# Dummy warm-up matmuls for TensorE before the transpose, attention-core and expert phases

A Trainium2 kernel in raw Bass, reviewed for correctness before it was run.

## The reference

~~~python
import numpy as np
import jax
import jax.numpy as jnp
def _softmax(x, axis=-1):
    return jax.nn.softmax(x, axis=axis)
def _gelu(x):
    return jax.nn.gelu(x, approximate=True)
def _silu(x):
    return jax.nn.silu(x)
def _sigmoid(x):
    return jax.nn.sigmoid(x)
def _layernorm(x, axis=-1, eps=1e-05):
    m = jnp.mean(x, axis=axis, keepdims=True)
    v = jnp.var(x, axis=axis, keepdims=True)
    return (x - m) / jnp.sqrt(v + eps)
def _scatter_add(tgt, idx, src, axis=0):
    return tgt.at[idx].add(src)
def _segment_sum(src, seg, n):
    return jax.ops.segment_sum(src, seg, n)
kernel_name = 'mk_hybrid_d1_jaxref_r8_30f164'
def setup_inputs(seed: int=0):
    np.random.seed(seed)
    _w = jnp.asarray
    def _L0_attn_a_setup():
        import jax, jax.numpy as jnp
        import numpy as np
        B, S, D = (4, 256, 128)
        key = jax.random.key(seed)
        k1, k2, k3, k4 = jax.random.split(key, 4)
        x = jax.random.normal(k1, (B, S, D), dtype=jnp.float32)
        Qw = jax.random.normal(k2, (D, D), dtype=jnp.float32) / 40
        Kw = jax.random.normal(k3, (D, D), dtype=jnp.float32) / 40
        Vw = jax.random.normal(k4, (D, D), dtype=jnp.float32) / 40
        return {'x': x, 'Qw': Qw, 'Kw': Kw, 'Vw': Vw}
    _L0_attn_a_in = _L0_attn_a_setup()
    def _L0_attn_b_setup():
        import jax, jax.numpy as jnp
        import numpy as np
        B, T, D = (2, 256, 128)
        H = 16
        HD = D // H
        DL = 64
        NR = 64
        EPS = 1.1920929e-07
        def _rms_norm(x, w):
            ms = jnp.mean(jnp.square(x), axis=-1, keepdims=True)
            return x * jax.lax.rsqrt(ms + EPS) * w
        key = jax.random.key(seed)
        ks = jax.random.split(key, 10)
        s = 0.02
        return {'x': jax.random.normal(ks[0], (B, T, D), dtype=jnp.float32), 'W_DQ': jax.random.normal(ks[1], (DL, HD), dtype=jnp.float32) * s, 'W_UQ': jax.random.normal(ks[2], (HD, DL), dtype=jnp.float32) * s, 'W_DKV': jax.random.normal(ks[3], (2 * DL, HD), dtype=jnp.float32) * s, 'W_UKV': jax.random.normal(ks[4], (2 * HD, 2 * DL), dtype=jnp.float32) * s, 'W_QR': jax.random.normal(ks[5], (NR, HD), dtype=jnp.float32) * s, 'W_KR': jax.random.normal(ks[6], (NR, HD), dtype=jnp.float32) * s, 'W_O': jax.random.normal(ks[7], (HD, HD), dtype=jnp.float32) * s, 'q_norm_w': jnp.ones((HD,), dtype=jnp.float32), 'k_norm_w': jnp.ones((HD,), dtype=jnp.float32)}
    _L0_attn_b_in = _L0_attn_b_setup()
    def _L0_ffn_setup():
        import jax, jax.numpy as jnp
        import numpy as np
        B, S, H, NH, E, F = (4, 128, 128, 16, 8, 512)
        D = H // NH
        EPS = 1e-05
        def _layernorm(x, g, b):
            mu = jnp.mean(x, axis=-1, keepdims=True)
            var = jnp.var(x, axis=-1, keepdims=True)
            return (x - mu) * jax.lax.rsqrt(var + EPS) * g + b
        key = jax.random.key(seed)
        ks = jax.random.split(key, 16)
        s = 0.02
        return {'x': jax.random.normal(ks[0], (B, S, H), jnp.float32), 'ln1_g': jnp.ones((H,), jnp.float32), 'ln1_b': jnp.zeros((H,), jnp.float32), 'ln2_g': jnp.ones((H,), jnp.float32), 'ln2_b': jnp.zeros((H,), jnp.float32), 'wq': jax.random.normal(ks[1], (H, H), jnp.float32) * s, 'bq': jnp.zeros((H,), jnp.float32), 'wk': jax.random.normal(ks[2], (H, H), jnp.float32) * s, 'bk': jnp.zeros((H,), jnp.float32), 'wv': jax.random.normal(ks[3], (H, H), jnp.float32) * s, 'bv': jnp.zeros((H,), jnp.float32), 'wo': jax.random.normal(ks[4], (H, H), jnp.float32) * s, 'bo': jnp.zeros((H,), jnp.float32), 'gate_w': jax.random.normal(ks[5], (H, E), jnp.float32) * s, 'gate_b': jnp.zeros((E,), jnp.float32), 'w1': jax.random.normal(ks[6], (E, H, F), jnp.float32) * s, 'b1': jnp.zeros((E, F), jnp.float32), 'w2': jax.random.normal(ks[7], (E, F, H), jnp.float32) * s, 'b2': jnp.zeros((E, H), jnp.float32)}
    _L0_ffn_in = _L0_ffn_setup()
    _d = {'L0_attn_a_x': _L0_attn_a_in['x'], 'L0_attn_a_Qw': _L0_attn_a_in['Qw'], 'L0_attn_a_Kw': _L0_attn_a_in['Kw'], 'L0_attn_a_Vw': _L0_attn_a_in['Vw'], 'L0_attn_b_W_DQ': _L0_attn_b_in['W_DQ'], 'L0_attn_b_W_UQ': _L0_attn_b_in['W_UQ'], 'L0_attn_b_W_DKV': _L0_attn_b_in['W_DKV'], 'L0_attn_b_W_UKV': _L0_attn_b_in['W_UKV'], 'L0_attn_b_W_QR': _L0_attn_b_in['W_QR'], 'L0_attn_b_W_KR': _L0_attn_b_in['W_KR'], 'L0_attn_b_W_O': _L0_attn_b_in['W_O'], 'L0_attn_b_q_norm_w': _L0_attn_b_in['q_norm_w'], 'L0_attn_b_k_norm_w': _L0_attn_b_in['k_norm_w'], 'L0_ffn_ln1_g': _L0_ffn_in['ln1_g'], 'L0_ffn_ln1_b': _L0_ffn_in['ln1_b'], 'L0_ffn_ln2_g': _L0_ffn_in['ln2_g'], 'L0_ffn_ln2_b': _L0_ffn_in['ln2_b'], 'L0_ffn_wq': _L0_ffn_in['wq'], 'L0_ffn_bq': _L0_ffn_in['bq'], 'L0_ffn_wk': _L0_ffn_in['wk'], 'L0_ffn_bk': _L0_ffn_in['bk'], 'L0_ffn_wv': _L0_ffn_in['wv'], 'L0_ffn_bv': _L0_ffn_in['bv'], 'L0_ffn_wo': _L0_ffn_in['wo'], 'L0_ffn_bo': _L0_ffn_in['bo'], 'L0_ffn_gate_w': _L0_ffn_in['gate_w'], 'L0_ffn_gate_b': _L0_ffn_in['gate_b'], 'L0_ffn_w1': _L0_ffn_in['w1'], 'L0_ffn_b1': _L0_ffn_in['b1'], 'L0_ffn_w2': _L0_ffn_in['w2'], 'L0_ffn_b2': _L0_ffn_in['b2']}
    _x0 = _d['L0_attn_a_x']
    _d['L0_attn_a_x'] = jax.random.normal(jax.random.fold_in(jax.random.key(seed), 1), (8, 256, 128), dtype=_x0.dtype)
    del _x0
    return _d
def reference(L0_attn_a_x, L0_attn_a_Qw, L0_attn_a_Kw, L0_attn_a_Vw, L0_attn_b_W_DQ, L0_attn_b_W_UQ, L0_attn_b_W_DKV, L0_attn_b_W_UKV, L0_attn_b_W_QR, L0_attn_b_W_KR, L0_attn_b_W_O, L0_attn_b_q_norm_w, L0_attn_b_k_norm_w, L0_ffn_ln1_g, L0_ffn_ln1_b, L0_ffn_ln2_g, L0_ffn_ln2_b, L0_ffn_wq, L0_ffn_bq, L0_ffn_wk, L0_ffn_bk, L0_ffn_wv, L0_ffn_bv, L0_ffn_wo, L0_ffn_bo, L0_ffn_gate_w, L0_ffn_gate_b, L0_ffn_w1, L0_ffn_b1, L0_ffn_w2, L0_ffn_b2):
    def _L0_attn_a_ref(x, Qw, Kw, Vw):
        import jax, jax.numpy as jnp
        import numpy as np
        B, S, D = (4, 256, 128)
        Q = x @ Qw
        K = x @ Kw
        V = x @ Vw
        d = x.shape[-1]
        S_len = x.shape[-2]
        mask = jnp.where(jnp.tril(jnp.ones((S_len, S_len), dtype=x.dtype)) == 0, -jnp.inf, 0.0).astype(x.dtype)
        scores = jnp.einsum('bqd,bkd->bqk', Q, K) / jnp.sqrt(jnp.asarray(d, x.dtype))
        scores = scores + mask
        attn = jax.nn.softmax(scores, axis=-1)
        return jnp.einsum('bqk,bkd->bqd', attn, V)
    def _L0_attn_b_ref(x, W_DQ, W_UQ, W_DKV, W_UKV, W_QR, W_KR, W_O, q_norm_w, k_norm_w):
        import jax, jax.numpy as jnp
        import numpy as np
        B, T, D = (2, 256, 128)
        H = 16
        HD = D // H
        DL = 64
        NR = 64
        EPS = 1.1920929e-07
        def _rms_norm(x, w):
            ms = jnp.mean(jnp.square(x), axis=-1, keepdims=True)
            return x * jax.lax.rsqrt(ms + EPS) * w
        b, t, d = x.shape
        scale = HD ** (-0.5)
        xh = x.reshape(b, t, H, HD).transpose(0, 2, 1, 3)
        c_q = jnp.einsum('bhtd,ld->bhtl', xh, W_DQ)
        q_c = jnp.einsum('bhtl,dl->bhtd', c_q, W_UQ)
        q_c_norm = _rms_norm(q_c, q_norm_w)
        q_r = jnp.einsum('bhtd,rd->bhtr', q_c_norm, W_QR)
        q = jnp.concatenate([q_c_norm, q_r], axis=-1)
        c_kv = jnp.einsum('bhtd,ld->bhtl', xh, W_DKV)
        kv = jnp.einsum('bhtl,dl->bhtd', c_kv, W_UKV)
        k_c, v_c = (kv[..., :HD], kv[..., HD:])
        k_c_norm = _rms_norm(k_c, k_norm_w)
        k_r = jnp.einsum('bhtd,rd->bhtr', xh, W_KR)
        k = jnp.concatenate([k_c_norm, k_r], axis=-1)
        scores = jnp.einsum('bhqd,bhkd->bhqk', q, k) * scale
        causal = jnp.triu(jnp.full((t, t), -jnp.inf, dtype=scores.dtype), k=1)
        attn = jax.nn.softmax(scores + causal, axis=-1)
        ctx = jnp.einsum('bhqk,bhkd->bhqd', attn, v_c)
        out = jnp.einsum('bhtd,od->bhto', ctx, W_O)
        return out.transpose(0, 2, 1, 3).reshape(b, t, d)
    def _L0_ffn_ref(x, ln1_g, ln1_b, ln2_g, ln2_b, wq, bq, wk, bk, wv, bv, wo, bo, gate_w, gate_b, w1, b1, w2, b2):
        import jax, jax.numpy as jnp
        import numpy as np
        B, S, H, NH, E, F = (4, 128, 128, 16, 8, 512)
        D = H // NH
        EPS = 1e-05
        def _layernorm(x, g, b):
            mu = jnp.mean(x, axis=-1, keepdims=True)
            var = jnp.var(x, axis=-1, keepdims=True)
            return (x - mu) * jax.lax.rsqrt(var + EPS) * g + b
        b, s, h = x.shape
        hn = _layernorm(x, ln1_g, ln1_b)
        q = (hn @ wq + bq).reshape(b, s, NH, D).transpose(0, 2, 1, 3)
        k = (hn @ wk + bk).reshape(b, s, NH, D).transpose(0, 2, 1, 3)
        v = (hn @ wv + bv).reshape(b, s, NH, D).transpose(0, 2, 1, 3)
        scores = jnp.einsum('bhqd,bhkd->bhqk', q, k) / jnp.sqrt(jnp.float32(D))
        attn = jax.nn.softmax(scores, axis=-1)
        o = jnp.einsum('bhqk,bhkd->bhqd', attn, v)
        o = o.transpose(0, 2, 1, 3).reshape(b, s, h)
        x = x + (o @ wo + bo)
        hn2 = _layernorm(x, ln2_g, ln2_b).reshape(-1, h)
        logits = hn2 @ gate_w + gate_b
        idx = jnp.argmax(logits, axis=-1)
        mid = jax.nn.relu(jnp.einsum('th,ehf->etf', hn2, w1) + b1[:, None, :])
        y = jnp.einsum('etf,efh->eth', mid, w2) + b2[:, None, :]
        moe = y[idx, jnp.arange(hn2.shape[0])]
        return x + moe.reshape(b, s, h)
    x = L0_attn_a_x
    x = x + _L0_attn_a_ref(_layernorm(x, axis=-1), L0_attn_a_Qw, L0_attn_a_Kw, L0_attn_a_Vw)
    x = x + _L0_ffn_ref(_layernorm(x, axis=-1), L0_ffn_ln1_g, L0_ffn_ln1_b, L0_ffn_ln2_g, L0_ffn_ln2_b, L0_ffn_wq, L0_ffn_bq, L0_ffn_wk, L0_ffn_bk, L0_ffn_wv, L0_ffn_bv, L0_ffn_wo, L0_ffn_bo, L0_ffn_gate_w, L0_ffn_gate_b, L0_ffn_w1, L0_ffn_b1, L0_ffn_w2, L0_ffn_b2)
    x = x + _L0_attn_b_ref(_layernorm(x, axis=-1), L0_attn_b_W_DQ, L0_attn_b_W_UQ, L0_attn_b_W_DKV, L0_attn_b_W_UKV, L0_attn_b_W_QR, L0_attn_b_W_KR, L0_attn_b_W_O, L0_attn_b_q_norm_w, L0_attn_b_k_norm_w)
    x = x + _L0_ffn_ref(_layernorm(x, axis=-1), L0_ffn_ln1_g, L0_ffn_ln1_b, L0_ffn_ln2_g, L0_ffn_ln2_b, L0_ffn_wq, L0_ffn_bq, L0_ffn_wk, L0_ffn_bk, L0_ffn_wv, L0_ffn_bv, L0_ffn_wo, L0_ffn_bo, L0_ffn_gate_w, L0_ffn_gate_b, L0_ffn_w1, L0_ffn_b1, L0_ffn_w2, L0_ffn_b2)
    return x
_drawn_inputs = setup_inputs
def setup_inputs(seed=0):
    import zlib
    import numpy as np
    out = dict(_drawn_inputs(seed))
    spreads = {'L0_attn_b_q_norm_w': (1.0, 0.6),
     'L0_attn_b_k_norm_w': (1.0, 0.6),
     'L0_ffn_ln1_g': (1.0, 0.6),
     'L0_ffn_ln1_b': (0.0, 0.8),
     'L0_ffn_ln2_g': (1.0, 0.2),
     'L0_ffn_ln2_b': (0.0, 0.1),
     'L0_ffn_bq': (0.0, 0.8),
     'L0_ffn_bk': (0.0, 0.8),
     'L0_ffn_bv': (0.0, 0.306),
     'L0_ffn_bo': (0.0, 0.1),
     'L0_ffn_gate_b': (0.0, 0.1),
     'L0_ffn_b1': (0.0, 0.315),
     'L0_ffn_b2': (0.0, 0.1)}
    factors = {'L0_attn_a_Qw': 8.0,
     'L0_attn_a_Kw': 8.0,
     'L0_attn_b_W_DQ': 8.0,
     'L0_attn_b_W_UQ': 8.0,
     'L0_attn_b_W_DKV': 8.0,
     'L0_attn_b_W_UKV': 8.0,
     'L0_attn_b_W_QR': 8.0,
     'L0_attn_b_W_KR': 8.0,
     'L0_attn_b_W_O': 8.0,
     'L0_ffn_wq': 8.0,
     'L0_ffn_wk': 8.0,
     'L0_ffn_wv': 4.876}
    for name, (base, spread) in spreads.items():
        noise = np.random.default_rng([zlib.crc32(name.encode()), seed]).standard_normal(out[name].shape)
        drawn = base * np.exp(spread * noise) if base else spread * noise
        out[name] = jnp.asarray(drawn.astype(out[name].dtype))
    for name, factor in factors.items():
        out[name] = (out[name] * factor).astype(out[name].dtype)
    return out
~~~

## The kernel before

This version passed the check below.

Parts that the change does not touch are left out, as marked.

~~~python
from contextlib import ExitStack
import concourse.bass as bass
from concourse import mybir
F32 = mybir.dt.float32
BF16 = mybir.dt.bfloat16
I32 = mybir.dt.int32
ALU = mybir.AluOpType
ACT = mybir.ActivationFunctionType
AX_X = mybir.AxisListType.X
P = 128
B, S = 8, 256
T = B * S
NT = T // P
CH = 512
NC = T // CH
H, DH = 16, 8
E, F = 8, 512
FC = F // P
NR = NT + E - 1
ROWS = 9 * DH
AUG = ROWS + 2
ROW = P + 1
SLOTS = 3
SLOT = H * S
LN_EPS = 1e-5
RMS_EPS = 1.1920929e-07
NEG = -1e30
HEAD_SCALE = DH ** -0.5
PB = P * S
QPARTS = 5
def at_least(eng, sem, count):
    if isinstance(count, int) and count <= 0:
        return
    eng.wait_ge(sem, count)
def hybrid_block_kernel(nc, a, out):
    ctx = ExitStack()
    with ctx:
        ctx.enter_context(nc.allow_non_contiguous_dma("small weights are laid out on load"))
        def sb(name, shape, dt=F32):
            return ctx.enter_context(nc.sbuf_tensor(name, shape, dt))
        def sems(prefix, names):
            each = {n: ctx.enter_context(nc.semaphore(prefix + "_" + n)) for n in names.split()}
            return each
        q_parts = nc.dram_tensor("q_parts", (B, QPARTS, P * S), BF16, kind="Internal")
        k_parts = nc.dram_tensor("k_parts", (B, 3, P * S), BF16, kind="Internal")
        routed_x = [nc.dram_tensor(f"routed_x{i}", (NR * P, ROW), F32, kind="Internal") for i in range(2)]
        moe_out = nc.dram_tensor("moe_out", (T + NR * P, P), F32, kind="Internal")
        X = sb("X", [P, T])
        HAT = sb("HAT", [P, NT * ROW])
        U = sb("U", [P, T])
        V = sb("V", [P, T])
        XT = sb("XT", [P, T])
        QP = sb("QP", [P, 3 * T], BF16)
        KP = sb("KP", [P, 3 * T], BF16)
        QS = sb("QS", [P, SLOTS * SLOT], BF16)
        KS = sb("KS", [P, SLOTS * SLOT], BF16)
        VP = sb("VP", [P, 2 * H * 32])
        PR = sb("PR", [P, 8 * CH])
        OT = sb("OT", [P, S])
        RC = sb("RC", [P, S])
        RES = sb("RES", [P, 2 * CH])
        MN = sb("MN", [P, 2 * 2 * 8])
        MHI = sb("MHI", [8, 2 * S], BF16)
        MLO = sb("MLO", [8, 2 * S], BF16)
# ... lines 65 to 69 left out
        WN = RES[:, 0:2 * P]
        WQ, WK, WV, WO = (sb(n, [P, P]) for n in ("WQ", "WK", "WV", "WO"))
        GW = sb("GW", [P, E])
        GBR = sb("GBR", [P, E])
        BVR = sb("BVR", [P, P])
        BOR = sb("BOR", [P, P])
        COLS = sb("COLS", [P, 8])
        BQ, BK, G1, BE1, G2, BE2, QNW, KNW = (COLS[:, i:i + 1] for i in range(8))
        EPS = sb("EPS", [P, 2])
        TABLE = sb("TABLE", [P, 1])
        BDQK = sb("BDQK", [P, 2 * P])
        BDQ, BDK = BDQK[:, 0:P], BDQK[:, P:2 * P]
        BDG, BDV, BDO = (sb(n, [P, P]) for n in ("BDG", "BDV", "BDO"))
        SMALL = sb("SMALL", [P, 64])
        IDF = sb("IDF", [P, P])
        IDB = sb("IDB", [P, P], BF16)
        MSK = sb("MSK", [P, 2 * P], BF16)
        MSKT = sb("MSKT", [P, P], BF16)
        TRI = sb("TRI", [P, P], BF16)
        ONB = sb("ONB", [P, P], BF16)
        SELN = [sb(f"SELN{g}", [P, P]) for g in range(2)]
        SELD = [sb(f"SELD{g}", [P, P]) for g in range(2)]
        BLK = sb("BLK", [P, P])
        BLKP = sb("BLKP", [P, P])
        REV = sb("REV", [P, E])
        J128 = sb("J128", [P, NT])
        I24 = sb("I24", [P, NR])
        ST = sb("ST", [P, NT * 6])
        tok = {n: sb("t_" + n, [P, NT]) for n in ("a", "b", "mean", "var", "std", "rstd", "c", "rt", "nm", "rs")}
        R = {n: RES[:, i * P:(i + 1) * P] for i, n in enumerate(("lg", "eq", "hot", "cnt", "s0", "s1", "slot"))}
        HOTB = sb("HOTB", [P, NT * E], BF16)
        RT_ = {n: sb("r_" + n, [P, E]) for n in ("n", "m0", "m1", "base")}
        TOP = sb("TOP", [P, NT])
        SLF = sb("SLF", [P, NT])
        SLOTI = sb("SLOTI", [P, NT], I32)
        CMP = RC[:, 0:NR * E]
        EXF = sb("EXF", [P, NR])
        EXI = sb("EXI", [P, NR], I32)
        IDS = sb("IDS", [P, NR], I32)
        bank = [ctx.enter_context(nc.psum_tensor(f"bank{i}", [P, CH], F32)) for i in range(8)]
        QT = QS[:, 0:2 * T].bitcast(F32)
        KT = QS[:, 2 * T:4 * T].bitcast(F32)
        PA = PR[:, 0:2 * S]
        PT = PR[:, 2 * S:4 * S]
        SQ, TOK = ([PR[:, o + i * CH:o + (i + 1) * CH] for i in range(n)] for o, n in ((0, 2), (2 * CH, 3)))
        MS, SD, INV = ([PR[:, 7 * CH + o + i * 64:7 * CH + o + (i + 1) * 64] for i in range(2)] for o in (0, P, 2 * P))
        KW, KK = PR[:, 5 * CH:6 * CH], PR[:, 6 * CH:7 * CH]
        TWS = V
        XS = [PR[:, i * ROW:(i + 1) * ROW] for i in range(4)]
        XST, YS, W1S, MIDT = ([PR[:, 4 * ROW + o + i * w:4 * ROW + o + (i + 1) * w] for i in range(n)]
                              for o, w, n in ((0, P, 2), (2 * P, P, 4), (6 * P, F, 2), (14 * P, F, 2)))
        FILL = QP[:, 0:2 * NR * ROW].bitcast(F32)
        GATH = XT
        RAW = [RES[:, g * S:(g + 1) * S] for g in range(2)]
# ... lines 124 to 127 left out
        norm_names = "var std hat xt_ps xt "
        parts_names = " qa ka r2 q_done parts0 parts1 parts2 parts3"
        pa = sems("a", norm_names + "q_ps k_ps v_ps q_ev k_ev v_ev scored maxed exped pt_ps pt o_ps done")
        core_names = ("qk_in0 qk_in1 qk_ready scored maxed m_t m_hi m_lo shift0 shift1 st exped pv v_padded raw0 raw1 selected "
                      "inverted normed projected added")
        ffn_names = ("v_var v_std v_hat v_xt_ps v_xt logits hot prefix slots experts "
                     "xs0 xs1 xs2 xs3 x_t x_tb w1 up mid ids relu down y xu back0 back1 back2 back3 done")
        s_pre = sems("p", norm_names + "var2 std2 q_ps k_ps v_ps v_ev u0 qk_ps sq ms sd scaled turned g_ps kw kk" + parts_names)
        s_core = sems("c", core_names)
        s_post = sems("e", ffn_names)
        routed = [sems(f"rows{i}", "scattered out0 out1 out2 out3") for i in range(2)]
        prep = sems("prep", "repeated product blocks")
        FFN, ATTN_B = "ffn", "attention b"
        LAYERS = (FFN, ATTN_B, FFN)
        EARLY = 12
        s_out = ctx.enter_context(nc.semaphore("s_out"))
# ... lines 144 to 176 left out
            dve_then(dve, dve.tensor_tensor(mean, me, mo, ALU.add))
            dve.tensor_scalar(mean, mean, 0.5, None, ALU.mult)
            dve_then(dve, dve.tensor_tensor(ta, ta, ta, ALU.mult))
            dve_then(dve, dve.scalar_tensor_tensor(out=var, in0=ta, scalar=float(P // 4), in1=tb,
                                                   op0=ALU.mult, op1=ALU.add))
            dve.tensor_scalar(var, var, 1.0 / P, None, ALU.mult).then_inc(s["var"], 1)
            dve.wait_ge(s["std"], 1)
            rstd = tok["rstd"][:, :]
            dve_then(dve, dve.reciprocal(rstd, tok["std"][:, :]))
            scale = rstd
            if twice:
                dve_then(dve, dve.tensor_tensor(ta, var, rstd, ALU.mult))
                dve.tensor_tensor(ta, ta, rstd, ALU.mult).then_inc(s["var2"], 1)
                dve.wait_ge(s["std2"], 1)
                dve_then(dve, dve.reciprocal(tb, tok["c"][:, :]))
                scale = tok["rt"][:, :]
                dve_then(dve, dve.tensor_tensor(scale, tb, rstd, ALU.mult))
            for t in range(NT):
                dve.tensor_scalar(hat_(t), tile_(src, t), mean[:, t:t + 1], scale[:, t:t + 1],
                                  ALU.subtract, ALU.mult).then_inc(s["hat"], 1)
        def ln_act(act, s, twice):
            act.activation(TABLE[:, :], EPS[:, 0:1], ACT.Sqrt)
            act.wait_ge(s["var"], 1)
            act.activation(tok["std"][:, :], tok["var"][:, :], ACT.Sqrt, bias=EPS[:, 0:1]).then_inc(s["std"], 1)
            if twice:
                act.wait_ge(s["var2"], 1)
                act.activation(tok["c"][:, :], tok["a"][:, :], ACT.Sqrt, bias=EPS[:, 0:1]).then_inc(s["std2"], 1)
        def transpose_pe(pe, s):
            for c in range(NC):
                pe.wait_ge(s["hat"], 4 * c + 4)
                for i in range(4):
                    last = pe.transpose(bank[c][:, i * P:(i + 1) * P], hat_(4 * c + i), IDF[:, :])
                last.then_inc(s["xt_ps"], 1)
        def transpose_act(act, s, gain=None, bias=None):
            for c in range(NC):
                act.wait_ge(s["xt_ps"], c + 1)
                dst = XT[:, c * CH:(c + 1) * CH]
                if gain is None:
                    act.activation(dst, bank[c][:, :], ACT.Copy).then_inc(s["xt"], 1)
                else:
                    act.activation(dst, bank[c][:, :], ACT.Identity, scale=gain, bias=bias).then_inc(s["xt"], 1)
        def attn_a_pe(pe):
            s = pa
            transpose_pe(pe, s)
            for c in range(NC):
                pe.wait_ge(s["xt"], c + 1)
                xc = XT[:, c * CH:(c + 1) * CH]
                if c == 0:
                    pe.wait_ge(ld["wa"], 48)
                if c >= 2:
                    pe.wait_ge(s["q_ev"], c - 1)
                    pe.wait_ge(s["k_ev"], c - 1)
                pe.matmul(bank[4 + c % 2][:, :], wa["Qw"][:, :], xc, start=True, stop=True).then_inc(s["q_ps"], 1)
                pe.matmul(bank[6 + c % 2][:, :], wa["Kw"][:, :], xc, start=True, stop=True).then_inc(s["k_ps"], 1)
                for i in range(4):
                    last = pe.matmul(bank[c][:, i * P:(i + 1) * P], tile_(XT, 4 * c + i), wa["Vw"][:, :],
                                     start=True, stop=True)
                last.then_inc(s["v_ps"], 1)
            pe.wait_ge(s["q_ev"], NC)
            pe.wait_ge(s["k_ev"], NC)
            pe.wait_ge(s["v_ev"], NC)
            for step_ in range(NT + 2):
                t = step_
                if t < NT:
                    b, w = t // 2, (t % 2 + 1) * P
                    at_least(pe, s["exped"], t - 1)
                    pe.matmul(bank[t % 2][:, 0:w], tile_(QT, t), KT[:, b * S:b * S + w], start=True, stop=False)
                    pe.matmul(bank[t % 2][:, w - P:w], IDB[:, :], MSK[:, 0:P], start=False, stop=True)\
                        .then_inc(s["scored"], 1)
                t = step_ - 1
# ... lines 247 to 262 left out
        def attn_a_act(act):
# ... lines 264 to 266 left out
            transpose_act(act, s)
            for c in range(NC):
                act.wait_ge(s["q_ps"], c + 1)
                act.activation(QT[:, c * CH:(c + 1) * CH], bank[4 + c % 2][:, :], ACT.Copy).then_inc(s["q_ev"], 1)
                act.wait_ge(s["v_ps"], c + 1)
                act.activation(V[:, c * CH:(c + 1) * CH], bank[c][:, :], ACT.Copy).then_inc(s["v_ev"], 1)
            act.activation(TABLE[:, :], EPS[:, 0:1], ACT.Exp)
            for t in range(NT + 1):
# ... lines 275 to 287 left out
        def attn_a_dve(dve):
            s = pa
            dve.wait_ge(ld["x"], 16)
            ln_dve(dve, s, X, False)
            for c in range(NC):
                dve.wait_ge(s["k_ps"], c + 1)
                dve.tensor_copy(KT[:, c * CH:(c + 1) * CH], bank[6 + c % 2][:, :]).then_inc(s["k_ev"], 1)
# ... lines 295 to 314 left out
        def core_pe(pe, s, causal, wout):
            def scores(b, n):
# ... lines 317 to 323 left out
                for qt in range(2):
# ... lines 325 to 327 left out
                    if causal and qt == 0:
                        last = pe.matmul(d, IDB[:, :], MSK[:, :], start=False, stop=True)
                    elif causal:
                        last = pe.matmul(d[:, P:S], IDB[:, :], MSK[:, 0:P], start=False, stop=True)
                last.then_inc(s["scored"], 1)
            def shifted(b, n):
# ... lines 334 to 339 left out
                for kt in range(2):
# ... lines 341 to 345 left out
                    if causal:
                        last = pe.matmul(d[:, 0:P], IDB[:, :], MSKT[:, :], start=False, stop=True)
                last.then_inc(s["st"], 1)
            def maxima(b, u):
# ... lines 350 to 384 left out
            def project(b):
                pe.wait_ge(s["normed"], b + 1)
                for i in range(2):
                    last = pe.matmul(bank[6][:, i * P:(i + 1) * P], OT[:, i * P:(i + 1) * P], wout[:, :],
                                     start=True, stop=True)
                last.then_inc(s["projected"], 1)
            def batch(b, now, before, last_):
                for n in range(H):
                    if now:
                        scores(b, n)
                    if before:
                        shifted(b - 1, n)
                    q, odd = n // 4, n % 2
                    if odd and q == 0 and last_:
                        values(b - 2, 3, n // 2)
                    if odd and q > 0 and before:
                        values(b - 1, q - 1, n // 2 % 2)
                    if n == 1 and before:
                        maxima(b - 1, 1)
                    if n == 9 and now:
                        maxima(b, 0)
                    if n in (6, 7, 8) and last_:
                        select(b - 2, n - 6)
                    if n == 8 and last_:
                        select(b - 2, 3)
                    if n == 14 and last_:
                        project(b - 2)
            pe.wait_ge(s_pre["q_done"], 2 * NC)
            pe.wait_ge(s_pre["v_ev"], NC)
            batch(0, True, False, False)
            batch(1, True, True, False)
            with pe.Fori(2, B) as b:
                batch(b, True, True, True)
            batch(B, False, True, True)
            batch(B + 1, False, False, True)
        def core_act(act, s, causal):
            def exps(b, n):
                act.wait_ge(s["st"], 16 * b + n + 1)
                if n % 4 == 0:
                    at_least(act, s["pv"], 4 * b + n // 4 - 1)
                w = CH - P if causal else CH
                act.activation(PR[:, (n % 8) * CH:(n % 8) * CH + w], bank[2 + n % 2][:, 0:w], ACT.Exp,
                               scale=HEAD_SCALE).then_inc(s["exped"], 1)
            def high(b, u):
                act.wait_ge(s["m_t"], 2 * b + u + 1)
                at_least(act, s["shift1"] if u else s["shift0"], 32 * b)
                act.activation(MHI[:, u * S:(u + 1) * S], bank[5][0:8, u * S:(u + 1) * S], ACT.Copy)\
                    .then_inc(s["m_hi"], 1)
            def raw(b, g):
                act.wait_ge(s["pv"], 4 * b + 2 * g + 2)
                at_least(act, s["selected"], b)
                act.activation(RAW[g], bank[7 if g else 4][:, 0:S], ACT.Copy).then_inc(s["raw1" if g else "raw0"], 1)
            def batch(b, now, before, last_):
                for n in range(H):
                    if before:
                        exps(b - 1, n)
# ... lines 441 to 455 left out
        def core_dve(dve, s, acc):
# ... lines 457 to 500 left out
            if acc is U:
                dve.wait_ge(s_pre["u0"], NT + 1)
            with dve.Fori(2, B) as b:
                batch(b, True, True, True)
            batch(B, False, True, True)
            batch(B + 1, False, False, True)
        def core_pool(pool, s, inner):
            def pad(b):
                src = V[:, bass.ds(b * S, S)].rearrange("p (k j r d) -> p k j r d", k=2, j=4, r=4)
                dst = VP[:, :].rearrange("p (k j r c) -> p k j r c", k=2, j=4, r=4)
                for r in range(4):
                    at_least(pool, s["pv"], 4 * b - 3 + r)
                    o = 16 * (r % 2)
                    pool.tensor_copy(dst[:, :, :, r, o:o + DH], src[:, :, :, r, :]).then_inc(s["v_padded"], 1)
            pool.wait_ge(s_pre["v_ev"], NC)
            pad(0)
            if inner:
                inner_residual(pool, s_pre)
            with pool.Fori(1, B) as b:
                pad(b)
        def core_sp(sp, s, parts):
            def store_parts(c):
                sp.wait_ge(s_pre["q_done"], 2 * (c + 1))
                sp.dma_start(bass.AP(k_parts, 6 * c * PB, [[S, P], [PB, 6], [1, S]]),
                             KP[:, 6 * c * S:6 * (c + 1) * S].rearrange("p (x s) -> p x s", s=S)).then_inc(parts[c], 16)
# ... lines 526 to 530 left out
            def load(b):
# ... lines 532 to 534 left out
                for i in range(3):
                    rows = slice(3 * DH * i, 3 * DH * (i + 1))
                    sp.dma_start(QS[rows, o:o + SLOT],
                                 bass.AP(q_parts, (QPARTS * b + i) * PB, [[SLOT, 3 * DH], [1, SLOT]])).then_inc(sem, 16)
                    sp.dma_start(KS[rows, o:o + SLOT],
                                 bass.AP(k_parts, 3 * b * PB, [[SLOT, 3 * DH], [1, SLOT]])).then_inc(sem, 16)
            def ready(b):
                sp.wait_ge((s["qk_in0"], s["qk_in1"])[b % 2], 96 * (b // 2 + 1))
                sp.sem_inc(s["qk_ready"], 1)
            def shift(b, u):
                sp.wait_ge(s["m_lo"], 2 * b + u + 1)
                o = slot_of(b) + u * 8 * S
                for row, m in ((ROWS, MHI), (ROWS + 1, MLO)):
                    sp.dma_start(QS[row:row + 1, o:o + 8 * S].rearrange("o (n t) -> o n t", t=S),
                                 m[:, u * S:(u + 1) * S]).then_inc(s["shift1"] if u else s["shift0"], 16)
            for c in range(NC):
                store_parts(c)
                if c == 1:
# ... lines 553 to 565 left out
        def second_part(act, s, c, i):
            act.wait_ge(s["r2"], 2 * c + i + 1)
            act.activation(part((QP, KP)[i], c, 1), halves(RES[:, i * CH:(i + 1) * CH]), ACT.Copy).then_inc(s["ka"], 1)
        def third_parts(pool, s):
            for c in range(NC):
                for i, buf in enumerate((QP, KP)):
                    pool.wait_ge(s["ka"], 2 * c + i + 1)
                    pool.tensor_tensor(part(buf, c, 2), halves(RES[:, i * CH:(i + 1) * CH]), part(buf, c, 1),
                                       ALU.subtract).then_inc(s["q_done"], 1)
        def ffn_pre_pe(pe, s):
            transpose_pe(pe, s)
            for c in range(NC):
                pe.wait_ge(s["xt"], c + 1)
                xc = XT[:, c * CH:(c + 1) * CH]
                at_least(pe, s["r2"], 2 * (c - 1))
                pe.matmul(bank[4 + c % 2][:, :], WQ[:, :], xc, start=True, stop=True).then_inc(s["q_ps"], 1)
                pe.matmul(bank[6 + c % 2][:, :], WK[:, :], xc, start=True, stop=True).then_inc(s["k_ps"], 1)
# ... lines 583 to 586 left out
        def ffn_pre_act(act, s):
            ln_act(act, s, True)
            transpose_act(act, s, G1, BE1)
            for c in range(NC):
                for i, (sem, bk, bias, buf) in enumerate(((s["q_ps"], 4, BQ, QP), (s["k_ps"], 6, BK, KP))):
                    act.wait_ge(sem, c + 1)
                    act.activation(part(buf, c, 0), halves(bank[bk + c % 2][:, :]), ACT.Identity, bias=bias)\
                        .then_inc(s["qa"], 1)
                for i in range(2):
                    second_part(act, s, c, i)
        def ffn_pre_dve(dve, s, first):
            ln_dve(dve, s, X, True, first)
            for c in range(NC):
                for i, (bk, bias, buf) in enumerate(((4, BQ, QP), (6, BK, KP))):
                    dve.wait_ge(s["qa"], 2 * c + i + 1)
                    at_least(dve, s["q_done"], 2 * (c - 1) + i + 1)
                    dve.scalar_tensor_tensor(out=halves(RES[:, i * CH:(i + 1) * CH]), in0=halves(bank[bk + c % 2][:, :]),
                                             scalar=bias, in1=part(buf, c, 0), op0=ALU.add, op1=ALU.subtract)\
                        .then_inc(s["r2"], 1)
                dve.wait_ge(s["v_ps"], c + 1)
                dve.tensor_tensor(V[:, c * CH:(c + 1) * CH].rearrange("p (t n) -> p t n", n=P),
                                  bank[c][:, :].rearrange("p (t n) -> p t n", n=P),
                                  BVR[:, :].rearrange("p (o n) -> p o n", o=1).to_broadcast([P, 4, P]), ALU.add)\
                    .then_inc(s["v_ev"], 1)
        def inner_residual(pool, s):
            for t in range(NT):
                pool.wait_ge(s["hat"], t + 1)
                pool.tensor_scalar(tile_(U, t), hat_(t), tok["c"][:, t:t + 1], None, ALU.mult)\
                    .then_inc(s["u0"], 1)
            pool.wait_ge(s["u0"], NT)
            u = U[:, :].rearrange("p (t n) -> p t n", n=P)
            pool.tensor_tensor(u, u, BOR[:, :].rearrange("p (o n) -> p o n", o=1).to_broadcast([P, NT, P]), ALU.add)\
                .then_inc(s["u0"], 1)
        def expert_reg(eng, i):
            return eng.value_load(EXI[0:1, i:i + 1], min_val=0, max_val=E - 1)
        def ffn_post_pe(pe, s, first_layer):
            v = dict(hat=s["v_hat"], xt_ps=s["v_xt_ps"])
            transpose_pe(pe, v)
            for t in range(NT):
                if t % 4 == 0:
                    pe.wait_ge(s["v_xt"], t // 4 + 1)
                last = pe.matmul(bank[4][:, t * E:(t + 1) * E], tile_(XT, t), GW[:, :], start=True, stop=True)
            last.then_inc(s["logits"], 1)
            pe.wait_ge(s["hot"], 1)
            pe.matmul(bank[5][:, 0:P], TRI[:, :], HOTB[:, :], start=True, stop=True)
            pe.matmul(bank[5][:, P:2 * P], ONB[:, :], HOTB[:, :], start=True, stop=True).then_inc(s["prefix"], 1)
            pe.wait_ge(s["experts"], 1)
            if first_layer:
                b_small_pe(pe)
                pe.wait_ge(prep["blocks"], 1)
            xs = (s["xs0"], s["xs1"], s["xs2"], s["xs3"])
            for k in range(NR + 2):
                i = k
                if i < NR:
                    pe.wait_ge(xs[i % 4], 16 * (i // 4 + 1))
                    at_least(pe, s["x_tb"], i - 1)
                    pe.transpose(bank[i % 2][:, 0:P], XS[i % 4][:, 0:P], IDF[:, :]).then_inc(s["x_t"], 1)
                i = k - 1
                if 0 <= i < NR:
                    pe.wait_ge(s["x_tb"], i + 1)
                    pe.wait_ge(s["w1"], i + 1)
                    at_least(pe, s["mid"], i - 1)
                    for c in range(FC):
                        last = pe.matmul(bank[2 + i % 2][:, c * P:(c + 1) * P], W1S[i % 2][:, c * P:(c + 1) * P],
                                         XST[i % 2], start=True, stop=True)
                    last.then_inc(s["up"], 1)
                i = k - 2
                if 0 <= i < NR:
                    e = expert_reg(pe, i)
                    pe.wait_ge(s["relu"], i + 1)
                    at_least(pe, s["y"], i - 1)
                    for c in range(FC):
                        last = pe.matmul(bank[6 + i % 2][:, 0:P], MIDT[i % 2][:, c * P:(c + 1) * P],
                                         W2[:, bass.ds(e * F + c * P, P)], start=(c == 0), stop=(c == FC - 1))
                    last.then_inc(s["down"], 1)
        def ffn_post_act(act, s):
            ln_act(act, dict(var=s["v_var"], std=s["v_std"]), False)
            transpose_act(act, dict(xt_ps=s["v_xt_ps"], xt=s["v_xt"]), G2, BE2)
            for k in range(NR + 1):
# ... lines 666 to 671 left out
                if i >= 0:
                    act.wait_ge(s["mid"], i + 1)
                    act.activation(MIDT[i % 2], MIDT[i % 2], ACT.Relu).then_inc(s["relu"], 1)
        def ffn_post_dve(dve, s, rows, first_layer, last_layer):
            ln_dve(dve, dict(var=s["v_var"], std=s["v_std"], hat=s["v_hat"]), U, False, EARLY)
            dve.wait_ge(s["logits"], 1)
# ... lines 678 to 725 left out
            dve.wait_ge(s["experts"], 1)
            if first_layer:
                b_small_dve(dve)
            expert = [expert_reg(dve, i) for i in range(2)]
# ... lines 730 to 734 left out
            for k in range(1, NR + 2):
# ... lines 736 to 749 left out
                if 0 <= i < NR:
                    dve.wait_ge(s["down"], i + 1)
                    at_least(dve, rows[f"out{i % 4}"], 16 * (i // 4))
                    dve.tensor_tensor(YS[i % 4], bank[6 + i % 2][:, 0:P], B2R[:, bass.ds(expert[i] * P, P)], ALU.add)\
                        .then_inc(s["y"], 1)
            for c in range(NC):
                c4 = slice(c * CH, (c + 1) * CH)
                dve.tensor_tensor(X[:, c4], X[:, c4], U[:, c4], ALU.add).then_inc(s["xu"], 1)
            dve.wait_ge(s["xu"], NC)
            for c in range(NC):
                c4 = slice(c * CH, (c + 1) * CH)
                dve.wait_ge(s[f"back{c}"], 16)
# ... lines 762 to 766 left out
        def rows_of(t):
            return bass.IndirectOffsetOnAxis(SLOTI[:, t:t + 1], 0)
        def ffn_post_pool(pool, s, rows, rx):
            pool.wait_ge(s["slots"], 1)
            for t in range(NT):
                pool.indirect_dma_start(bass.AP(rx, 0, [[ROW, NR * P], [1, ROW]]), rows_of(t),
                                        HAT[:, t * ROW:(t + 1) * ROW], None).then_inc(rows["scattered"], 16)
            for i in range(NR):
                pool.wait_ge(s["ids"], i + 1)
                pool.wait_ge(s["y"], i + 1)
                pool.indirect_dma_start(bass.AP(moe_out, 0, [[P, T + NR * P], [1, P]]),
                                        bass.IndirectOffsetOnAxis(IDS[:, i:i + 1], 0), YS[i % 4], None)\
                    .then_inc(rows[f"out{i % 4}"], 16)
        def ffn_post_sp(sp, s, rows, rx, last_layer):
            xs = (s["xs0"], s["xs1"], s["xs2"], s["xs3"])
            sp.wait_ge(rows["scattered"], 16 * NT)
            for i in range(NR):
                at_least(sp, s["x_t"], i - 3)
                at_least(sp, s["ids"], i - 3)
                sp.dma_start(XS[i % 4], bass.AP(rx, i * P * ROW, [[ROW, P], [1, ROW]])).then_inc(xs[i % 4], 16)
            for i in range(4):
                sp.wait_ge(rows[f"out{i}"], 16 * ((NR - 1 - i) // 4 + 1))
            for c in range(NC):
                sp.dma_start(GATH[:, c * CH:(c + 1) * CH].rearrange("p (t c) -> p t c", c=P),
                             bass.AP(moe_out, c * CH * P, [[P, P], [P * P, CH // P], [1, P]])).then_inc(s[f"back{c}"], 16)
            if last_layer:
                for c in range(NC):
                    sp.wait_ge(s["done"], c + 1)
                    sp.dma_start(bass.AP(out.tensor, c * CH * P, [[P, P], [P * P, CH // P], [1, P]]),
                                 X[:, c * CH:(c + 1) * CH].rearrange("p (t c) -> p t c", c=P)).then_inc(s_out, 16)
                sp.wait_ge(s_out, 16 * NC)
        def b_small_pe(pe):
            pe.wait_ge(prep["repeated"], 1)
# ... lines 800 to 804 left out
        GROUPS = NT // 2
        QKB, VB = (7, 0, 3), (1, 2)
        def b_pre_pe(pe, s):
            transpose_pe(pe, s)
            for step_ in range(GROUPS + 3):
                g = step_
                c = g // 2
                if g < GROUPS:
                    pe.wait_ge(s["xt"], 2 if c == 0 else NC)
                    at_least(pe, s["scaled"], g - 2)
                    for i in range(2):
# ... lines 816 to 843 left out
        def b_pre_act(act, s):
            ln_act(act, s, False)
            transpose_act(act, s)
            for step_ in range(GROUPS + 5):
# ... lines 848 to 858 left out
                if step_ % 2 == 0 and 0 <= c < NC:
                    act.wait_ge(s["v_ps"], c + 1)
                    act.activation(V[:, c * CH:(c + 1) * CH], bank[VB[c % 2]][:, :], ACT.Copy).then_inc(s["v_ev"], 1)
                c = (step_ - 6) // 2
                if step_ % 2 == 0 and 0 <= c < NC:
# ... lines 864 to 895 left out
        def b_pre_dve(dve, s, first):
# ... lines 897 to 899 left out
            for step_ in range(GROUPS + 4):
# ... lines 901 to 916 left out
                if step_ % 2 == 0 and 0 <= c < NC:
# ... lines 918 to 924 left out
                    dve.scalar_tensor_tensor(out=halves(RES[:, 0:CH]), in0=halves(bank[4][:, :]), scalar=QNW,
                                             in1=part(QP, c, 0), op0=ALU.mult, op1=ALU.subtract).then_inc(s["r2"], 1)
                c = (step_ - 5) // 2
                if step_ % 2 and 0 <= c < NC:
                    dve.wait_ge(s["qa"], 2 * c + 2)
                    at_least(dve, s["q_done"], 2 * c)
                    dve.tensor_tensor(halves(RES[:, CH:2 * CH]), halves(KK), part(KP, c, 0), ALU.subtract)\
                        .then_inc(s["r2"], 1)
        def parts_of(p):
            return (p["parts0"], p["parts1"], p["parts2"], p["parts3"])
        block = ctx.enter_context(nc.Block())
        @block.sync
        def _(sp):
# ... lines 938 to 984 left out
            for n, layer in enumerate(LAYERS):
                if n:
                    clear(sp, s_post)
                core_sp(sp, s_core, parts_of(s_pre))
                k += 1
                phase_end(sp, ph["sp"], k)
                clear(sp, s_pre)
                clear(sp, s_core)
                if layer is ATTN_B:
                    k += 1
                    phase_end(sp, ph["sp"], k)
                else:
                    ffn_post_sp(sp, s_post, routed[n // 2], routed_x[n // 2], n == len(LAYERS) - 1)
                    k += 1
                    phase_end(sp, ph["sp"], k)
        @block.gpsimd
        def _(pool):
# ... lines 1002 to 1008 left out
            def where(buf, pattern, cm, base, op, fill):
                done(pool.affine_select(out=buf, in_=buf, compare_op=op, fill=fill, base=base, pattern=pattern,
                                        channel_multiplier=cm))
            for buf, v in ((IDF, 0.0), (IDB, 0.0), (MSK, NEG), (MSKT, 0.0), (TRI, 1.0), (BLK, 1.0), (BLKP, 1.0),
                           (SELN[0], 0.0), (SELN[1], 0.0), (SELD[0], 0.0), (SELD[1], 0.0)):
                done(pool.memset(buf[:, :], v))
            done(pool.memset(MSK[:, 0:P], 0.0))
            for buf in (IDF, IDB):
                where(buf[:, :], [[-1, P]], 1, 0, ALU.not_equal, 1.0)
            where(MSK[:, 0:P], [[-1, P]], 1, 0, ALU.is_ge, NEG)
            where(MSKT[:, :], [[1, P]], -1, 0, ALU.is_ge, NEG)
            where(TRI[:, :], [[1, P]], -1, -1, ALU.is_ge, 0.0)
# ... lines 1021 to 1049 left out
            for n, layer in enumerate(LAYERS):
                third_parts(pool, s_pre)
                core_pool(pool, s_core, layer is FFN)
                k += 1
                phase_end(pool, ph["pool"], k)
                if layer is FFN:
                    ffn_post_pool(pool, s_post, routed[n // 2], routed_x[n // 2])
                k += 1
                phase_end(pool, ph["pool"], k)
        @block.scalar
        def _(act):
# ... lines 1061 to 1063 left out
            for n, layer in enumerate(LAYERS):
                if layer is ATTN_B:
                    b_pre_act(act, s_pre)
                else:
                    ffn_pre_act(act, s_pre)
                core_act(act, s_core, layer is ATTN_B)
                k += 1
                phase_end(act, ph["act"], k)
                if layer is FFN:
                    ffn_post_act(act, s_post)
                k += 1
                phase_end(act, ph["act"], k)
        @block.vector
        def _(dve):
# ... lines 1078 to 1088 left out
            for n, layer in enumerate(LAYERS):
                if layer is ATTN_B:
                    b_pre_dve(dve, s_pre, NT)
                else:
                    ffn_pre_dve(dve, s_pre, EARLY if n else NT - 1)
                core_dve(dve, s_core, X if layer is ATTN_B else U)
                k += 1
                phase_end(dve, ph["dve"], k)
                if layer is FFN:
                    ffn_post_dve(dve, s_post, routed[n // 2], n == 0, n == len(LAYERS) - 1)
                k += 1
                phase_end(dve, ph["dve"], k)
        @block.tensor
        def _(pe):
            pe.wait_ge(cst["pool"], 19)
            attn_a_pe(pe)
            k = 1
            phase_end(pe, ph["pe"], k)
            for n, layer in enumerate(LAYERS):
                if layer is ATTN_B:
                    b_pre_pe(pe, s_pre)
                else:
                    ffn_pre_pe(pe, s_pre)
                core_pe(pe, s_core, layer is ATTN_B, BDO if layer is ATTN_B else WO)
                k += 1
                phase_end(pe, ph["pe"], k)
                if layer is FFN:
                    ffn_post_pe(pe, s_post, n == 0)
                k += 1
                phase_end(pe, ph["pe"], k)
_A, _B, _FF = "L0_attn_a_", "L0_attn_b_", "L0_ffn_"
_NAMES = {n: _A + n for n in ("x", "Qw", "Kw", "Vw")}
_NAMES |= {n: _B + n for n in ("W_DQ", "W_UQ", "W_DKV", "W_UKV", "W_QR", "W_KR", "W_O", "q_norm_w", "k_norm_w")}
_NAMES |= {n: _FF + n for n in ("ln1_g", "ln1_b", "ln2_g", "ln2_b", "wq", "bq", "wk", "bk", "wv", "bv", "wo", "bo",
                                "gate_w", "gate_b", "w1", "b1", "w2", "b2")}
def kernel(**inputs):
    import numpy as np
    import concourse.bacc as bacc
    from concourse.bass_utils import run_bass_kernel_spmd
    nc = bacc.Bacc("TRN2", target_bir_lowering=False, num_devices=1)
    arrays, args = {}, {}
    for short, name in _NAMES.items():
        arr = np.ascontiguousarray(inputs[name])
        arrays[f"in_{short}"] = arr
        args[short] = nc.dram_tensor(f"in_{short}", arr.shape, mybir.dt.from_np(arr.dtype), kind="ExternalInput").ap()
    out = nc.dram_tensor("out_x", (B, S, P), F32, kind="ExternalOutput").ap()
    hybrid_block_kernel(nc, args, out)
    r = run_bass_kernel_spmd(nc, [arrays], core_ids=[0])
    return r.results[0]["out_x"]
~~~

## The change

The change keeps the TensorE clock gate open across the stretches where the engine would otherwise sit idle. A helper `warm` issues 16 throwaway 256-column bf16 matmuls of `IDB` against `MSK` into a PSUM bank that is idle at that moment. They run before every layernorm transpose, before the attention core while the third bf16 parts are still being produced, and before the expert loop near the end of the token scatter. Results are meant to be unchanged, because every bank so written is overwritten by a `start=True` matmul before anyone reads it.

~~~diff
--- before.py
+++ after.py
@@ -19,8 +19,9 @@
 NR = NT + E - 1
 ROWS = 9 * DH
 AUG = ROWS + 2
 ROW = P + 1
+WARM = 16
 SLOTS = 3
 SLOT = H * S
 LN_EPS = 1e-5
 RMS_EPS = 1.1920929e-07
@@ -200,9 +201,13 @@
             act.activation(tok["std"][:, :], tok["var"][:, :], ACT.Sqrt, bias=EPS[:, 0:1]).then_inc(s["std"], 1)
             if twice:
                 act.wait_ge(s["var2"], 1)
                 act.activation(tok["c"][:, :], tok["a"][:, :], ACT.Sqrt, bias=EPS[:, 0:1]).then_inc(s["std2"], 1)
+        def warm(pe, n, bk=7):
+            for _ in range(n):
+                pe.matmul(bank[bk][:, 0:S], IDB[:, :], MSK[:, :], start=True, stop=True)
         def transpose_pe(pe, s):
+            warm(pe, WARM)
             for c in range(NC):
                 pe.wait_ge(s["hat"], 4 * c + 4)
                 for i in range(4):
                     last = pe.transpose(bank[c][:, i * P:(i + 1) * P], hat_(4 * c + i), IDF[:, :])
@@ -408,10 +413,12 @@
                     if n == 8 and last_:
                         select(b - 2, 3)
                     if n == 14 and last_:
                         project(b - 2)
+            pe.wait_ge(s_pre["v_ev"], NC)
+            pe.wait_ge(s_pre["r2"], 2 * NC)
+            warm(pe, WARM, 0)
             pe.wait_ge(s_pre["q_done"], 2 * NC)
-            pe.wait_ge(s_pre["v_ev"], NC)
             batch(0, True, False, False)
             batch(1, True, True, False)
             with pe.Fori(2, B) as b:
                 batch(b, True, True, True)
@@ -618,9 +625,9 @@
             pool.tensor_tensor(u, u, BOR[:, :].rearrange("p (o n) -> p o n", o=1).to_broadcast([P, NT, P]), ALU.add)\
                 .then_inc(s["u0"], 1)
         def expert_reg(eng, i):
             return eng.value_load(EXI[0:1, i:i + 1], min_val=0, max_val=E - 1)
-        def ffn_post_pe(pe, s, first_layer):
+        def ffn_post_pe(pe, s, rows, first_layer):
             v = dict(hat=s["v_hat"], xt_ps=s["v_xt_ps"])
             transpose_pe(pe, v)
             for t in range(NT):
                 if t % 4 == 0:
@@ -633,8 +640,10 @@
             pe.wait_ge(s["experts"], 1)
             if first_layer:
                 b_small_pe(pe)
                 pe.wait_ge(prep["blocks"], 1)
+            pe.wait_ge(rows["scattered"], 16 * (NT - 2))
+            warm(pe, WARM)
             xs = (s["xs0"], s["xs1"], s["xs2"], s["xs3"])
             for k in range(NR + 2):
                 i = k
                 if i < NR:
@@ -1112,9 +1121,9 @@
                 core_pe(pe, s_core, layer is ATTN_B, BDO if layer is ATTN_B else WO)
                 k += 1
                 phase_end(pe, ph["pe"], k)
                 if layer is FFN:
-                    ffn_post_pe(pe, s_post, n == 0)
+                    ffn_post_pe(pe, s_post, routed[n // 2], n == 0)
                 k += 1
                 phase_end(pe, ph["pe"], k)
 _A, _B, _FF = "L0_attn_a_", "L0_attn_b_", "L0_ffn_"
 _NAMES = {n: _A + n for n in ("x", "Qw", "Kw", "Vw")}
~~~

## The check

The check is the build for the chip, then a run in the instruction-level simulator with its race detector on. The run must end, and the outputs must be finite and agree with the reference within bounds. The ways it can end:

A. it passes
B. a data race: two accesses to the same memory (SBUF, PSUM or DRAM) that nothing orders, a PSUM bank conflict among them
C. a semaphore race: a wait that different increments can meet, or an increment or clear that is not ordered with a wait and can change what the wait sees
D. deadlock or hang: instructions wait on each other for ever, whether the build finds the cycle, the simulator stops, or the run times out
E. NaN or inf turns up in an output or on the way
F. wrong values: finite, but they differ from the reference by more than the check allows
G. a read of memory that was never written or still holds another tile's data, or an access out of bounds
H. the build refuses the kernel: no space, an operand or instruction that the hardware rules do not allow, or a check of the builder such as low-precision accumulation
I. the chip stops the program with an error

## The review, before the run

**The new wait on the scatter semaphore (least trusted).** `ffn_post_pe` now does `pe.wait_ge(rows["scattered"], 16 * (NT - 2))`, which is 224. The increments come from `ffn_post_pool`. After a single `pool.wait_ge(s["slots"], 1)` it issues 16 indirect DMAs back to back, each with `.then_inc(rows["scattered"], 16)`, 256 in all.

Nothing separates those DMAs, so all 16 may be in flight on one semaphore. The count 224 can be met by any 14 of them, or by parts of all 16. The Trainium skill's DMA page says that DMAs are not ordered by sharing a queue, and that an intermediate value does not tell which transfer landed.

The visible waits on DMA semaphores elsewhere avoid this. `ffn_post_sp` waits for the full `16 * NT`. `xs0..3`, `out0..3` and `back0..3` are split so that one transfer is in flight per semaphore. `ld["wa"], 48` appears to be a full count for three weights.

Here TensorE reads nothing that was scattered, so no data race follows from the wait. The wait itself is still met by different increments, and a detector that checks semaphores would object. It is safe only if the detector treats DMAs of the Pool queue as completing in order.

**Bank 7, warm in `transpose_pe`.** The earlier users of bank 7 are in the previous phase.
- After a core, `project` waits for `normed`, which comes after the `RAW` copies out of bank 7.
- After `ffn_post`, tile i=21 of `down` sits in bank 7. The last TensorE wait in that loop is `at_least(pe, s["y"], i - 1)` at i=22, which is 21 and covers tiles 0 to 20 only. Safety therefore rests on `phase_end`, whose body is not shown. It takes each engine's own semaphore and a phase number, and SP clears semaphores right after it, so a full barrier is the natural reading.
- Inside the new phase the next writers of bank 7 are TensorE itself, with matmuls such as K chunk 1, `QKB[0]`, or `down` at i=1. They follow in program order with `start=True`.

**Bank 0, warm in `core_pe`.**
- In `ffn_pre`, the last reader of bank 0 is the DVE bias add for c=0, covered by `pe.wait_ge(s_pre["v_ev"], NC)`.
- In `b_pre`, bank 0 is one of `QKB` and holds groups 1, 4 and 7. Its consumers precede `scaled`, then the turned chunks, `qa` and `r2`. Waiting for `r2` at 2*NC = 8 covers group 7 transitively.
- `r2` is incremented twice per chunk by DVE alone, 8 in all, so that wait is unambiguous.
- The first real scores still wait for `q_done`. Moving `v_ev` ahead of it loses no ordering.

**Bank 7, warm before the expert loop.** `b_small_pe` uses banks not shown, but TensorE waits for `prep["blocks"]` first. The transposes, logits and prefix use banks 0 to 5.

**Accumulation bits.** Each warm matmul is `start=True, stop=True`. No group is open in its bank, and every later group there begins with `start=True`. Back-to-back TensorE writes to one region already occur in the accumulating pairs.

**Operands.** `pe.wait_ge(cst["pool"], 19)` covers the fills of `IDB` and both halves of `MSK`, which are within the first 15 Pool operations. Shapes fit: [128,128] by [128,256] into 256 fp32 columns. `NEG` = -1e30 stays finite, and zero times it is zero.

**Deadlock.** The scatter needs `slots`, which DVE sets after `prefix`. TensorE has already issued `prefix` and passed `experts`. `r2` and `v_ev` need nothing from TensorE after the wait. No cycle.

**Semaphore lifetime.** `routed[n // 2]` gives index 0 and 1 for the two FFN layers after the first attention, matching Pool and SP. No visible line clears it. `r2` is cleared by SP only after the core's `phase_end`.

**Numerics.** No real operand changes.

Chances: A 0.31, B 0.06, C 0.57, D 0.02, E 0.01, F 0.01, G 0.01, H 0.01, I 0.00.

Forecast: C

## The result

The version failed with a semaphore race.

~~~text
SemaphoreRace: PE (I-7418) waits for semaphore $215 rows0_scattered >= 224, which can be met by Pool (I-1162) (incremented it to 16), Pool (I-1165) (incremented it to 32), Pool (I-1168) (incremented it to 48), Pool (I-1171) (incremented it to 64), Pool (I-1174) (incremented it to 80), Pool (I-1177) (incremented it to 96), Pool (I-1180) (incremented it to 112), Pool (I-1183) (incremented it to 128), Pool (I-1186) (incremented it to 144), Pool (I-1189) (incremented it to 160), Pool (I-1192) (incremented it to 176), Pool (I-1195) (incremented it to 192), Pool (I-1198) (incremented it to 208), Pool (I-1201) (incremented it to 224) and also by Pool (I-1168) (incremented it to 48), Pool (I-1171) (incremented it to 64), Pool (I-1174) (incremented it to 80), Pool (I-1177) (incremented it to 96), Pool (I-1180) (incremented it to 112), Pool (I-1183) (incremented it to 128), Pool (I-1186) (incremented it to 144), Pool (I-1189) (incremented it to 160), Pool (I-1192) (incremented it to 176), Pool (I-1195) (incremented it to 192), Pool (I-1198) (incremented it to 208), Pool (I-1201) (incremented it to 224), Pool (I-1204) (incremented it to 240), Pool (I-1207) (incremented it to 256): on hardware the wait may pass after either.
~~~

## The repair

A later version passed the same check. Against the failing version:

~~~diff
--- before.py
+++ after.py
@@ -635,20 +635,20 @@
                 last = pe.matmul(bank[4][:, t * E:(t + 1) * E], tile_(XT, t), GW[:, :], start=True, stop=True)
             last.then_inc(s["logits"], 1)
             pe.wait_ge(s["hot"], 1)
             pe.matmul(bank[5][:, 0:P], TRI[:, :], HOTB[:, :], start=True, stop=True)
             pe.matmul(bank[5][:, P:2 * P], ONB[:, :], HOTB[:, :], start=True, stop=True).then_inc(s["prefix"], 1)
             pe.wait_ge(s["experts"], 1)
             if first_layer:
                 b_small_pe(pe)
                 pe.wait_ge(prep["blocks"], 1)
-            pe.wait_ge(rows["scattered"], 16 * (NT - 2))
-            warm(pe, WARM)
+            pe.wait_ge(rows["scattered"], 16 * NT)
+            warm(pe, WARM // 2)
             xs = (s["xs0"], s["xs1"], s["xs2"], s["xs3"])
             for k in range(NR + 2):
                 i = k
                 if i < NR:
                     pe.wait_ge(xs[i % 4], 16 * (i // 4 + 1))
                     at_least(pe, s["x_tb"], i - 1)
                     pe.transpose(bank[i % 2][:, 0:P], XS[i % 4][:, 0:P], IDF[:, :]).then_inc(s["x_t"], 1)
                 i = k - 1
                 if 0 <= i < NR:
~~~

## Why

The fault is one new line in `ffn_post_pe`: `pe.wait_ge(rows["scattered"], 16 * (NT - 2))`. With `NT = 16`, TensorE waits for 224.

The increments come from `ffn_post_pool`. After one `pool.wait_ge(s["slots"], 1)`, a loop over `t in range(NT)` issues 16 indirect DMAs. Each ends in `.then_inc(rows["scattered"], 16)`, and no wait stands between them. All 16 can be in flight at once on one semaphore, whose final value is 256.

The value 224 is the sum of fourteen of the sixteen increments, and the wait does not say which fourteen. The tool prints two sets that meet it.
- The first runs from I-1162 to I-1201, the increments to 16 through 224. In issue order these are trips t = 0 to 13.
- The second runs from I-1168 to I-1207, the increments to 48 through 256. These are t = 2 to 15, with the first two scatters still missing.

In both sets the numbers step by 3, which gives 14 instructions each. The wait may therefore pass with different scatters outstanding, and that is the objection: "on hardware the wait may pass after either". The second set also shows that the checker does not assume completion in issue order for DMAs issued by Pool. The name `rows0_scattered` belongs to `routed[0]`, so the report is about the first FFN layer. The third layer runs the same code on `routed[1]`. The run reports nothing about it.

The version before had a wait on the same semaphore and passed. In `ffn_post_sp`, `sp.wait_ge(rows["scattered"], 16 * NT)` waits for 256. All sixteen increments are needed to reach 256, so only one set can meet it.

The repair changes two lines. The line that removes the fault is `pe.wait_ge(rows["scattered"], 16 * NT)`. TensorE now waits for the same total as SP, and the set of completions behind the wait is unique. This is a cure: the wait now has one meaning, whatever order the DMAs finish in.

The other line, `warm(pe, WARM // 2)`, has nothing to do with the race. It changes only how many dummy matmuls are issued into bank 7 and touches no semaphore. A likely reading is that a later start leaves a shorter gap to fill. No timing is shown, so this is not settled.

The rest of the change stands in the passing version: the warm-ups in `transpose_pe`, the warm-up into bank 0 in `core_pe`, the added `r2` wait, and the move of `v_ev` ahead of `q_done`. None of them caused the failure, and the check accepts them.

If the early start were wanted, the last two scatters could increment a semaphore of their own. TensorE would then wait for the full 224 of the first one, and SP would wait for both. This is not run.

## On a chip

As written, probably only the checker objects. The wait was added for nothing but matmuls that read `IDB` and `MSK` and write bank 7, while the routed rows reach TensorE through SP's full wait and the `xs` semaphores, so an early pass would only shift the warm-up in time. This rests on the code; had TensorE read scattered rows after this wait, the Trainium skill's page "DMA: Bandwidth & Descriptors" says that an intermediate count does not tell which bytes have landed.

## The review in hindsight

The forecast was right, and for the right cause. The deciding step was to set the wait against its producers: "The count 224 can be met by any 14 of them, or by parts of all 16", with 16 unguarded DMAs in `ffn_post_pool` and a total of 256. Two further steps kept the letter straight. Comparing the line with SP's full `16 * NT` showed what the kernel does elsewhere. Noting that TensorE reads nothing that was scattered kept the finding a semaphore race and not a data race.

One doubt was left open: "It is safe only if the detector treats DMAs of the Pool queue as completing in order". The message closes it, since its second set leaves out the first two scatters. The rule on DMA ordering cited two paragraphs before it already argued against in-order completion.

The closures for banks 0 and 7, the `r2` count and the absence of a deadlock agree with the later pass, which keeps those parts.

## What to carry to other kernels

When a change adds a wait on an existing DMA semaphore, count the increments that can be in flight at that moment. If the awaited value needs some of them but not all, different transfers can satisfy it, and the checker can refuse it, as here, even when the waiter reads none of the data. Wait for the full total, or give the subset that matters its own semaphore and wait for the full total of that one. A wait added only for timing is held to the same rule as one that guards data.
